# A change to a kernel

A Trainium2 kernel in raw Bass. Each change is traced through the code before it is run; then its result is given, and at the end why.

## The inputs

From the reference program:

~~~python
kernel_name = 'mk_xattn_ffn_d4_seqx_r8_cc85b9'
~~~

The reference program's inputs, by name, type and shape:

~~~text
x: float32 [32, 64, 128]
ctx_1024: float32 [32, 64, 128]
mask_Bx1xSxS2_ik0: int32 [32, 1, 64, 64]
L0_ffn_w1: float32 [512, 128]
L0_ffn_conv_w: float32 [512, 1, 3]
L0_ffn_conv_b: float32 [512]
L0_ffn_w2: float32 [128, 512]
L1_xattn_Wk: float32 [128, 128]
L1_xattn_Wq: float32 [128, 128]
L1_xattn_Wv: float32 [128, 128]
L1_xattn_Wu: float32 [128, 128]
L1_xattn_bu: float32 [128]
L1_ffn_Wg: float32 [128, 8]
L1_ffn_bg: float32 [8]
L1_ffn_W1: float32 [8, 128, 512]
L1_ffn_b1: float32 [8, 512]
L1_ffn_W2: float32 [8, 512, 128]
L1_ffn_b2: float32 [8, 128]
L2_xattn_Wq: float32 [16, 128, 8]
L2_xattn_Wk: float32 [16, 128, 8]
L2_xattn_Wv: float32 [16, 128, 8]
L2_xattn_Wo: float32 [128, 128]
L2_xattn_bo: float32 [128]
L2_ffn_phi: float32 [128, 64, 32]
L2_ffn_W: float32 [64, 128, 128]
L2_ffn_b: float32 [64, 128]
L3_xattn_Wq: float32 [128, 128]
L3_xattn_bq: float32 [128]
L3_xattn_Wk: float32 [128, 128]
L3_xattn_bk: float32 [128]
L3_xattn_Wv: float32 [128, 128]
L3_xattn_bv: float32 [128]
L3_xattn_Wo: float32 [128, 128]
L3_xattn_bo: float32 [128]
L3_ffn_proj_w: float32 [6, 128]
L3_ffn_anchors: float32 [6, 6]
L3_ffn_routing_temp: float32 []
L3_ffn_w1: float32 [6, 128, 64]
L3_ffn_w2: float32 [6, 64, 128]
~~~

## The kernel

This version passes the check below. Parts that the changes do not touch are left out, as marked.

~~~python
from contextlib import ExitStack
import concourse.bass as bass
from concourse import mybir
F32 = mybir.dt.float32
BF16 = mybir.dt.bfloat16
I32 = mybir.dt.int32
ALU = mybir.AluOpType
ACT = mybir.ActivationFunctionType
AX = mybir.AxisListType
B, S, D = 32, 64, 128
N = B * S
T = N // 128
G = 4
TILES = 39
# ... lines 15 to 22 left out
        self.nc, self.name, self.ctx, self.own = nc, name, ExitStack(), []
# ... lines 24 to 38 left out
class Norm:
    def __init__(self, nc, core, st, name, banks, by_quarters=False):
        self.nc, self.core, self.banks, self.by_quarters = nc, core, banks, by_quarters
# ... lines 42 to 69 left out
        out, own = self.rows(g) if self.by_quarters else (self.core.xnT[:, 512 * g:512 * g + 512], self.banks[g])
# ... lines 71 to 84 left out
        out, own = self.rows(g) if self.by_quarters else (self.core.xnT[:, 512 * g:512 * g + 512], self.banks[g])
        self.nc.scalar.activation(out, own, ACT.Copy).then_inc(self.xnT_a, 1)
    def turn(self, pe, g):
        for k in range(4):
            pe.wait_ge(self.xn_v if k < 2 else self.xn_a, 2 * g + k % 2 + 1)
            last = self.nc.tensor.transpose(self.banks[g][:, 128 * k:128 * k + 128], self.core.xn[:, 4 * g + k, :], self.core.ident[:])
        last.then_inc(self.turned_done, 1)
    def ready(self, pe, g):
        pe.wait_ge(self.xnT_a if g < G // 2 else self.xnT_v, g % 2 + 1)
class Queries:
    def __init__(self, nc, core, st, w, norm, banks, kT, own_values, values, ring):
        self.nc, self.core, self.w, self.norm, self.banks = nc, core, w, norm, banks
# ... lines 97 to 124 left out
        own = self.own_values[rows].rearrange("p (t b m d) -> p b t m d", b=2, m=8, d=8)
        for b in range(2):
            copy(apart[rows, :, :, b, g, :], own[:, b]).then_inc(self.zeroed, 1)
    def spread(self, t):
        return spread_heads(self.nc, self.core, self.kT, self.ring[t % 4], t)
def spread_heads(nc, core, kT, out, t):
    own = kT[:, 128 * t:128 * t + 128].unsqueeze(1).broadcast_to([128, 8, 128])
# ... lines 132 to 135 left out
def first_norm(nc, core, name):
    x = core.x
    with Step(nc, name) as st:
# ... lines 139 to 178 left out
        def _(pe):
            pe.wait_ge(core.loaded["consts"], core.consts_count)
            for g in range(G):
                norm.turn(pe, g)
INVERSE = float(0x7EF311C3)
def warp(nc, core):
# ... lines 185 to 187 left out
    with Step(nc, "warp") as st:
# ... lines 189 to 220 left out
        core.bit_meanvar = core.gates[:].rearrange("p t e -> p (t e)")[:, 0:2 * T].rearrange("p (t n) -> p t n", n=2)
# ... lines 222 to 417 left out
        def _(dve):
            dve.wait_ge(core.loaded["bit"], 32)
            for n in range(2):
                nc.vector.tensor_reduce(sums[:, n:n + 1], core.bit_in[:, n, :], AX.X, ALU.add,
# ... lines 422 to 525 left out
def bit_ffn(nc, core):
    H, C = 512, 4
    x, xn = core.x, core.xn
    with Step(nc, "bit") as st:
# ... lines 530 to 581 left out
        def _(pe):
# ... lines 583 to 624 left out
            for t in range(T + 3):
# ... lines 626 to 633 left out
                if t == T + 1:
                    pe.wait_ge(h_done, T)
                    norm.turn(pe, 0)
            norm.turn(pe, 1)
            ask(0)
            norm.turn(pe, 2)
            ask(1)
            pe.wait_ge(inT_done, 3 * G)
            norm.turn(pe, 3)
# ... lines 643 to 696 left out
        def _(dve):
# ... lines 698 to 702 left out
            def quantise(g):
                dve.wait_ge(xn_v, g + 1)
                dve.wait_ge(xn_a, g + 1)
                nc.vector.tensor_reduce(in_peak[:, tiles(g)], xn[:, tiles(g), :], AX.X, ALU.max,
# ... lines 707 to 720 left out
            def measure(t):
                dve.wait_ge(h_done, t + 1)
                own = slice(t, t + 1)
                nc.vector.tensor_reduce(peak[:, own], h[t % 3][:], AX.X, ALU.max, apply_absolute_value=True).then_inc(peak_done, 1)
# ... lines 725 to 786 left out
def attend(nc, core, name, score, value, output, mix_scale, spread, keys, prepared, next_norm, sets=1, loads=(), read=None,
# ... lines 788 to 791 left out
    with Step(nc, name) as st:
# ... lines 793 to 810 left out
        both = [bank[:].rearrange("p n s -> p (n s)") for bank in scores]
# ... lines 812 to 819 left out
        def _(pool):
            def spread_keys(t):
                if t >= 4:
                    pool.wait_ge(score_done, t - 3)
                spread(keys[t % 4], t).then_inc(keys_done, 1)
# ... lines 825 to 838 left out
        def _(pe):
# ... lines 840 to 846 left out
            def turn(t, j, done, free):
                pe.wait_ge(share_done, t + 1)
                if t:
                    pe.wait_ge(free, t)
                for k in range(4):
                    m = 4 * j + k
                    last = nc.tensor.transpose(turned[j][:, k, :], prob[t % 4][:, 2 * m:2 * m + 2, :], core.ident[:])
                last.then_inc(done, 1)
# ... lines 855 to 870 left out
            for i in R:
# ... lines 872 to 881 left out
                if there(i - 2):
                    turn(i - 2, 0, turned_a, probT_a)
                    turn(i - 2, 1, turned_b, probT_b)
                if i == T + 3:
                    pe.wait_ge(prob_done, T)
                    norm.turn(pe, 0)
            norm.turn(pe, 1)
            norm.turn(pe, 2)
            for g in range(G):
                if g == 2:
                    pe.wait_ge(added, T)
                    keep_busy(nc, core, spare, 12)
                    norm.turn(pe, 3)
# ... lines 895 to 899 left out
        def _(act):
# ... lines 901 to 916 left out
            def take_turned(t, j, ready, done):
                act.wait_ge(ready, t + 1)
                if t >= 2:
                    act.wait_ge(mix_done, t - 1)
                nc.scalar.activation(probT[t % 2][:, 4 * j:4 * j + 4, :], turned[j][:], ACT.Copy).then_inc(done, 1)
            for i in R:
# ... lines 923 to 926 left out
                if there(i - 2):
                    take_turned(i - 2, 0, turned_a, probT_a)
                    take_turned(i - 2, 1, turned_b, probT_b)
# ... lines 930 to 949 left out
        def _(dve):
            def largest(t):
# ... lines 952 to 954 left out
                nc.vector.tensor_reduce(under[t % 2][:], scores[t % 2][:], AX.X, ALU.max, negate=True).then_inc(top_done, 1)
# ... lines 956 to 959 left out
            def sum_up(t):
                dve.wait_ge(prob_done, t + 1)
                nc.vector.tensor_reduce(total[t % 2][:], prob[t % 4][:], AX.X, ALU.add).then_inc(total_done, 1)
# ... lines 963 to 1019 left out
        own = own.rearrange("p (j h s) -> p h j s", j=2, h=H)
# ... lines 1021 to 1048 left out
def choose_two(nc, st, dve, act_half, done, logits, first, weights, E):
# ... lines 1050 to 1058 left out
    for i, src in enumerate((logits, rest)):
        nc.vector.tensor_reduce(top[:, i, :], src[:], AX.X, ALU.max).then_inc(step, 1)
# ... lines 1061 to 1065 left out
        nc.vector.tensor_reduce(rank[:], equal[:], AX.X, ALU.max).then_inc(step, 1)
# ... lines 1067 to 1090 left out
    core.moe_w1, core.moe_w2 = room("w1", [128, E, F]), room("w2", [128, E, C * D])
    core.sums = room("sums", [128, 2, 128], BF16)
    core.count, core.block_no, core.lane, core.spare_row = room("count", [128, 128]), room("block_no", [128, 2 * T]), room("lane", [128, 1]), room("spare_row", [128, TILES])
    core.moe_in = life.enter_context(nc.semaphore("moe_in"))
# ... lines 1095 to 1097 left out
def moe(nc, core):
    E, F, C, M = 8, 512, 4, 2 * T
# ... lines 1100 to 1103 left out
    with Step(nc, "expert") as st:
# ... lines 1105 to 1144 left out
        core.l2_values, core.l2_ring = values, [ring[:, 1024 * n:1024 * n + 1024] for n in range(4)]
        core.l2_queries = queries = Queries(nc, core, st, core.l2, norm, [bank[:] for bank in moved + down], core.early[:, 0:N],
                                            core.early[:, N:2 * N], values, core.l2_ring)
# ... lines 1148 to 1167 left out
        def _(pool):
# ... lines 1169 to 1184 left out
            queries.spread(0).then_inc(first_keys, 1)
# ... lines 1186 to 1192 left out
        def _(pe):
# ... lines 1194 to 1263 left out
            norm.turn(pe, 0)
            keep_busy(nc, core, spare, 10)
            norm.turn(pe, 1)
            pe.wait_ge(hiddenT_done, TILES)
            keep_busy(nc, core, spare, 10)
            norm.turn(pe, 2)
# ... lines 1270 to 1273 left out
            norm.turn(pe, 3)
# ... lines 1275 to 1327 left out
        def _(dve):
# ... lines 1329 to 1339 left out
            for k, src in enumerate((gates, rest)):
                done(nc.vector.tensor_reduce(top[:, k, :], src[:], AX.X, ALU.max))
                done(nc.vector.tensor_tensor(equal[:], src[:], wide(top[:, k, :]), ALU.is_equal))
                done(nc.vector.tensor_tensor(equal[:], equal[:], first, ALU.mult))
                done(nc.vector.tensor_reduce(best[:], equal[:], AX.X, ALU.max))
# ... lines 1345 to 1358 left out
            done(nc.vector.tensor_reduce(place[:].rearrange("p (k t) -> p k t", k=2), numbers[:], AX.X, ALU.add))
# ... lines 1360 to 1374 left out
            done(nc.vector.tensor_reduce(of_tile[:], past[:], AX.X, ALU.add))
            nc.vector.tensor_scalar_min(expert[:], of_tile[:], E - 1.0).then_inc(expert_done, 1)
            dve.wait_ge(row_done, 1)
            high, low = row_ps[:, 0:TILES], row_ps[:, TILES:2 * TILES]
            done(nc.vector.tensor_scalar(second[:], high, 128.0, None, ALU.mult))
# ... lines 1380 to 1470 left out
        return nc.tensor.matmul(out[:, 0:128], core.ones16[:], core.bias16[:, 1 if masked else 2, :], start=False, stop=True)
    attend(nc, core, name, score, lambda t, m: values[:, t, m], output, 1.0,
           lambda out, t: spread_heads(nc, core, queries.kT, out, t), queries.ring, 1 if masked else 4, next_norm, **read)
def l2_attention(nc, core):
    head_attention(nc, core, "l2", core.l2, True, core.l2_queries, "ln5")
def l3_attention(nc, core):
    E = 6
    def code_group(pe, g, bank):
        if g == 0:
            pe.wait_ge(core.loaded["code"], core.code_loads)
        for t in range(4 * g, 4 * g + 4):
            last = nc.tensor.matmul(bank[:, E * t:E * t + E], core.xnT[:, 128 * t:128 * t + 128], core.code_w[:], start=True, stop=True)
        return last
    def take_codes(act, bank):
        nc.scalar.activation(core.code[:], bank[:, 0:T * E].rearrange("p (t e) -> p t e", e=E), ACT.Tanh, scale=1.0 / 0.3)
    head_attention(nc, core, "l3", core.l3, False, core.l3_queries, "ln7", read=code_group, on_act=take_codes)
def soft_moe(nc, core):
    a = core.a
    I, SC, P4 = 8, 256, 4
    with Step(nc, "soft") as st:
        phi = core.phi
        W = [st.sb(f"W{p}", [128, 8, D]) for p in range(2)]
        bias = [st.sb(f"bias{p}", [128, 2, D]) for p in range(2)]
        spread = [core.l3_ring[:].rearrange("p (t s) -> p t s", t=T), st.sb("spread1", [128, T, SC])]
        comb = core.l3_values[:].rearrange("p (t s) -> p t s", t=T)
        combT = st.sb("combT", [128, 2, T, 128])
        high = st.sb("high", [128, 2, SC])
        tall = st.sb("tall", [128, SC])
        peak = st.sb("peak", [128, SC])
        low = st.sb("low", [128, 2, SC])
        part = st.sb("part", [128, SC])
        total = st.sb("total", [128, SC])
        inv = st.sb("inv", [128, SC])
        slots = [st.sb(f"slots{n}", [128, 2, 2, SC]) for n in range(3)]
        outs = [st.sb(f"outs{n}", [128, 2, 2, 2, D]) for n in range(3)]
        acc = st.sb("acc", [128, T, D])
        own = st.sb("own", [128, I, T])
        neg = st.sb("neg", [128, I, T])
        gap = st.sb("gap", [128, I, T])
        scale = st.sb("scale", [128, I, T])
        sums = st.sb("sums", [128, I, T])
        token = st.sb("token", [128, 3, T])
        slot_ps = [st.ps(f"slot_ps{h}", [128, 2, SC]) for h in range(2)]
        turn_ps = [st.ps(f"turn_ps{n}", [128, 2, 2, 128]) for n in range(2)]
        expert_ps = [st.ps(f"expert_ps{c}", [128, 2, 2, D]) for c in range(2)]
        mix_ps = st.ps("mix_ps", [128, 4, D])
        swap_ps = st.ps("swap_ps", [128, 2, SC])
        W_in = [st.sem(f"W_in{p}") for p in range(2)]
        logit_done, logit_taken = st.sem("logit_done"), st.sem("logit_taken")
        high_step, tall_done, tall_swapped, peak_done = (st.sem("high_step"), st.sem("tall_done"), st.sem("tall_swapped"),
                                                         st.sem("peak_done"))
        own_done, neg_done, gap_done, scale_done = st.sem("own_done"), st.sem("neg_done"), st.sem("gap_done"), st.sem("scale_done")
        comb_done, low_done, exp_done = st.sem("comb_done"), st.sem("low_done"), st.sem("exp_done")
        sum_step, part_done, part_swapped = st.sem("sum_step"), st.sem("part_done"), st.sem("part_swapped")
        total_done, inv_done, share_done = st.sem("total_done"), st.sem("inv_done"), st.sem("share_done")
        turn_done, turn_taken = st.sem("turn_done"), st.sem("turn_taken")
        slot_done, slot_taken = st.sem("slot_done"), st.sem("slot_taken")
        expert_done, expert_taken = st.sem("expert_done"), st.sem("expert_taken")
        mix_done, added = st.sem("mix_done"), st.sem("added")
        token_step, put_done = st.sem("token_step"), st.sem("put_done")
        flat = lambda bank: bank[:].rearrange("p a b -> p (a b)")
        flat4 = lambda bank: bank[:].rearrange("p a b s -> p (a b s)")
        norm = Norm(nc, core, st, "ln6", [flat4(turn_ps[0]), flat4(turn_ps[1]), flat(slot_ps[0]), flat(slot_ps[1])])
        kept = core.l1_asked[:].rearrange("p g h j k q -> p (g h j k q)")
        core.l3_queries = queries = Queries(nc, core, st, core.l3, norm, [flat(swap_ps), flat4(expert_ps[0]), flat4(expert_ps[1]), flat(mix_ps)],
                                            kept[:, 0:N], kept[:, N:2 * N], core.l3_values[:], [core.l3_ring[:, 1024 * n:1024 * n + 1024] for n in range(4)])
        block = st.block()
        quarter = lambda k: slice(4 * k, 4 * k + 4)
        wide = lambda v: v[:].unsqueeze(1).broadcast_to([128, 4, SC])
        @block.sync
        def _(sp):
            for i in range(I):
                if i >= 2:
                    sp.wait_ge(expert_done, 16 * (i - 1))
                    sp.wait_ge(expert_taken, 16 * (i - 1))
                for c in range(2):
                    sp.dma_start(W[i % 2][:, 4 * c:4 * c + 4, :], a["soft_W"][2 * i + c]).then_inc(W_in[i % 2], 16)
                    sp.dma_start(bias[i % 2][:, c, :], a["soft_b_rows"][2 * i + c]).then_inc(W_in[i % 2], 16)
        @block.tensor
        def _(pe):
# ... lines 1551 to 1556 stand in the diff
                    pe.wait_ge(logit_taken, 8)
                for tt in range(2):
                    t = 2 * k + tt
                    last = nc.tensor.matmul(slot_ps[k % 2][:, tt, :], core.xnT[:, 128 * t:128 * t + 128],
                                            phi[:, 2 * j:2 * j + 2, :], start=True, stop=True)
                last.then_inc(logit_done, 1)
            def swap_tall(j):
                pe.wait_ge(tall_done, j + 1)
                if j:
                    pe.wait_ge(peak_done, j)
                nc.tensor.matmul(swap_ps[:, 0, :], core.halves[:], tall[:], start=True, stop=True).then_inc(tall_swapped, 1)
            def swap_part(j):
                pe.wait_ge(part_done, j + 1)
                if j:
                    pe.wait_ge(total_done, j)
                nc.tensor.matmul(swap_ps[:, 1, :], core.halves[:], part[:], start=True, stop=True).then_inc(part_swapped, 1)
            def turn(i, k):
                pe.wait_ge(comb_done, 4 * i + k // 2 + 1)
                if 8 * i + k >= 2:
                    pe.wait_ge(turn_taken, 8 * i + k - 1)
                for c in range(2):
                    for tt in range(2):
                        last = nc.tensor.transpose(turn_ps[k % 2][:, c, tt, :], comb[:, 2 * k + tt, 128 * c:128 * c + 128],
                                                   core.ident[:])
                last.then_inc(turn_done, 1)
            def fill_slots(i, g):
                u = 8 * i + g
                pe.wait_ge(share_done, 4 * i + g // 2 + 1)
                if g:
# ... lines 1586 to 1591 stand in the diff
                        rows = slice(64 * h, 64 * h + 64)
                        last = nc.tensor.matmul(slot_ps[h][:, tt, :], core.xn[rows, t, :], spread[i % 2][rows, t, :],
                                                start=True, stop=True)
                last.then_inc(slot_done, 1)
            def experts(i, g, c):
                u = 8 * i + g
                if g == 0 and c == 0:
                    pe.wait_ge(W_in[i % 2], 64 * (i // 2 + 1))
                pe.wait_ge(slot_taken, u + 1)
                if u:
                    pe.wait_ge(expert_taken, 2 * u - 1 + c)
                for h in range(2):
                    for tt in range(2):
                        for j in range(4):
                            last = nc.tensor.matmul(expert_ps[c][32 * j:32 * j + 32, h, tt, :],
                                                    slots[u % 3][:, h, tt, 128 * c + 32 * j:128 * c + 32 * j + 32],
                                                    W[i % 2][:, 4 * c + j, :], start=True, stop=True, tile_position=(0, 32 * j))
                last.then_inc(expert_done, 1)
            def mix(i, g):
                u = 8 * i + g
                pe.wait_ge(expert_taken, 2 * u + 2)
                pe.wait_ge(turn_taken, 8 * i + g + 1)
                if u:
                    pe.wait_ge(added, u)
                for tt in range(2):
                    for c in range(2):
                        for h in range(2):
                            last = nc.tensor.matmul(mix_ps[64 * h:64 * h + 64, tt, :],
                                                    combT[:, c, 2 * g + tt, 64 * h:64 * h + 64], outs[u % 3][:, c, h, tt, :],
                                                    start=(c == 0), stop=(c == 1))
                last.then_inc(mix_done, 1)
            pe.wait_ge(core.loaded["phi"], 16)
            pe.wait_ge(core.loaded["halves"], 16)
            for k in range(8):
                logits(0, k)
            logits(1, 0)
            logits(1, 1)
            swap_tall(0)
            for k in range(2, 8):
                logits(1, k)
# ... lines 1632 to 1638 stand in the diff
                if i:
                    experts(i - 1, 7, 0)
                    experts(i - 1, 7, 1)
                    mix(i - 1, 6)
                    swap_part(i)
                if i and ahead:
                    logits(i + 1, 0)
# ... lines 1646 to 1657 stand in the diff
                        swap_tall(i + 1)
                    fill_slots(i, g)
                    experts(i, g - 1, 1)
                    if g >= 2:
                        mix(i, g - 2)
            experts(I - 1, 7, 0)
            experts(I - 1, 7, 1)
            mix(I - 1, 6)
            norm.turn(pe, 0)
            mix(I - 1, 7)
            norm.turn(pe, 1)
            norm.turn(pe, 2)
            queries.ask(pe, 0)
            pe.wait_ge(expert_taken, 16 * I)
            queries.ask(pe, 1)
            norm.turn(pe, 3)
            queries.ask(pe, 2)
            pe.wait_ge(added, 8 * I)
            queries.ask(pe, 3)
        @block.scalar
        def _(act):
            def take_logits(j, k):
                act.wait_ge(logit_done, 8 * j + k + 1)
                if j >= 2 and k == 0:
                    act.wait_ge(slot_done, 8 * (j - 1))
                nc.scalar.activation(spread[j % 2][:, 2 * k:2 * k + 2, :], slot_ps[k % 2][:], ACT.Copy).then_inc(logit_taken, 1)
            def take_turned(i, k):
                act.wait_ge(turn_done, 8 * i + k + 1)
                nc.scalar.activation(combT[:, :, 2 * k:2 * k + 2, :], turn_ps[k % 2][:], ACT.Copy).then_inc(turn_taken, 1)
            def take_slots(i, g):
                u = 8 * i + g
                act.wait_ge(slot_done, u + 1)
                if u >= 3:
                    act.wait_ge(expert_done, 2 * u - 4)
                for h in range(2):
                    last = nc.scalar.activation(slots[u % 3][:, h], slot_ps[h][:], ACT.Copy)
                last.then_inc(slot_taken, 1)
            def exp_comb(j, k):
                if j == 0:
                    act.wait_ge(own_done, 2 * k + 2)
                elif k == 0:
                    act.wait_ge(neg_done, j + 1)
                    act.wait_ge(turn_done, 8 * j)
                for t in range(4 * k, 4 * k + 4):
                    last = nc.scalar.activation(comb[:, t, :], spread[j % 2][:, t, :], ACT.Exp, bias=(neg if j else own)[:, j, t:t + 1],
                                                accum_out=sums[:, j, t:t + 1])
                last.then_inc(comb_done, 1)
            def exp_gap(j):
                act.wait_ge(gap_done, j)
                nc.scalar.activation(scale[:, j, :], gap[:, j, :], ACT.Exp).then_inc(scale_done, 1)
            def exp_spread(j, k):
                act.wait_ge(low_done, 4 * j + k + 1)
                nc.scalar.activation(spread[j % 2][:, quarter(k), :], spread[j % 2][:, quarter(k), :], ACT.Exp).then_inc(exp_done, 1)
            for k in range(8):
                take_logits(0, k)
            exp_comb(0, 0)
            exp_comb(0, 1)
            take_logits(1, 0)
            take_logits(1, 1)
            exp_comb(0, 2)
            exp_spread(0, 0)
            exp_comb(0, 3)
            exp_spread(0, 1)
            take_logits(1, 2)
            take_logits(1, 3)
            exp_spread(0, 2)
            exp_spread(0, 3)
            for k in range(4, 8):
                take_logits(1, k)
# ... lines 1727 to 1738 stand in the diff
                            exp_comb(i + 1, h)
                        if h == 0:
                            exp_gap(i + 1)
                        if 2 <= h < 6:
                            exp_spread(i + 1, h - 2)
                    elif g == 5:
                        norm.begin()
                        norm.deviate(act, 0)
                    elif g == 6:
                        norm.shift_rows(act, 0)
            norm.deviate(act, 1)
            norm.shift_rows(act, 1)
            norm.take_a(act, 0)
            norm.deviate(act, 2)
            norm.shift_rows(act, 2)
            norm.take_a(act, 1)
            norm.deviate(act, 3)
            norm.shift_rows(act, 3)
            queries.take_a(act, 0)
            queries.take_a(act, 2)
        @block.gpsimd
        def _(pool):
            def lower(j, k):
                pool.wait_ge(peak_done, j + 1)
                pool.wait_ge(comb_done, 4 * j + k + 1)
                nc.gpsimd.tensor_tensor(spread[j % 2][:, quarter(k), :], spread[j % 2][:, quarter(k), :], wide(peak),
                                        ALU.subtract).then_inc(low_done, 1)
            def share(j, k):
                pool.wait_ge(inv_done, j + 1)
                nc.gpsimd.tensor_tensor(spread[j % 2][:, quarter(k), :], spread[j % 2][:, quarter(k), :], wide(inv),
                                        ALU.mult).then_inc(share_done, 1)
            clear_released(nc, pool)
            for j in range(I):
                if j:
                    for k in range(4):
                        lower(j, k)
                    for k in range(4):
                        share(j, k)
                else:
                    pool.wait_ge(share_done, 1)
                    share(0, 1)
                    pool.wait_ge(tall_done, 2)
                    share(0, 2)
                    share(0, 3)
            pool.wait_ge(core.kept_in, 16)
            pool.wait_ge(turn_done, 8 * I)
            queries.lay_apart(pool)
            for t in range(4):
# ... lines 1787 to 1803 stand in the diff
                    dve.wait_ge(tall_swapped, j)
                nc.vector.tensor_tensor(tall[:], high[:, 0, :], high[:, 1, :], ALU.max).then_inc(tall_done, 1)
                dve.wait_ge(own_done, 8 * j + 8)
                if j:
                    nc.vector.tensor_tensor(neg[:, j, :], neg[:, j - 1, :], own[:, j, :], ALU.min).then_inc(neg_done, 1)
                    dve.wait_ge(neg_done, j + 1)
                    nc.vector.tensor_tensor(gap[:, j, :], neg[:, j, :], neg[:, j - 1, :], ALU.subtract).then_inc(gap_done, 1)
                else:
                    nc.vector.tensor_copy(neg[:, 0, :], own[:, 0, :]).then_inc(neg_done, 1)
            def take_peak(j):
                dve.wait_ge(tall_swapped, j + 1)
                if j:
                    dve.wait_ge(low_done, 4 * j)
                nc.vector.tensor_tensor(peak[:], tall[:], swap_ps[:, 0, :], ALU.max).then_inc(peak_done, 1)
            def lower_first(k):
                dve.wait_ge(peak_done, 1)
                dve.wait_ge(comb_done, k + 1)
                nc.vector.tensor_tensor(spread[0][:, quarter(k), :], spread[0][:, quarter(k), :], wide(peak),
                                        ALU.subtract).then_inc(low_done, 1)
            def share_first():
                dve.wait_ge(inv_done, 1)
                nc.vector.tensor_tensor(spread[0][:, quarter(0), :], spread[0][:, quarter(0), :], wide(inv),
                                        ALU.mult).then_inc(share_done, 1)
            def add_up(j, k):
                dve.wait_ge(exp_done, 4 * j + k + 1)
                for m in range(2):
                    here = spread[j % 2][:, 4 * k + 2 * m:4 * k + 2 * m + 2, :]
                    if k == 0 and m == 0:
                        if j:
                            dve.wait_ge(part_done, j)
                        dve_first.append(here)
                    elif k == 0:
                        nc.vector.tensor_tensor(low[:], dve_first[-1], here, ALU.add).then_inc(sum_step, 1)
                    else:
                        dve.wait_ge(sum_step, 7 * j + 2 * k + m - 1)
                        nc.vector.tensor_tensor(low[:], low[:], here, ALU.add).then_inc(sum_step, 1)
                if k == 3:
                    dve.wait_ge(sum_step, 7 * j + 7)
                    if j:
                        dve.wait_ge(part_swapped, j)
                    nc.vector.tensor_tensor(part[:], low[:, 0, :], low[:, 1, :], ALU.add).then_inc(part_done, 1)
            def invert(j):
                dve.wait_ge(part_swapped, j + 1)
                nc.vector.tensor_tensor(total[:], part[:], swap_ps[:, 1, :], ALU.add).then_inc(total_done, 1)
                dve.wait_ge(total_done, j + 1)
                if j:
                    dve.wait_ge(share_done, 4 * j)
                nc.vector.reciprocal(inv[:], total[:]).then_inc(inv_done, 1)
            def take_experts(i, g, c):
                u = 8 * i + g
                dve.wait_ge(expert_done, 2 * u + c + 1)
                if u >= 3:
                    dve.wait_ge(mix_done, u - 2)
                nc.vector.tensor_tensor(outs[u % 3][:, c].rearrange("p h t d -> p (h t) d"),
                                        expert_ps[c][:].rearrange("p h t d -> p (h t) d"),
                                        bias[i % 2][:, c, :].unsqueeze(1).broadcast_to([128, 4, D]),
                                        ALU.add).then_inc(expert_taken, 1)
            def add(i, g):
                u = 8 * i + g
                dve.wait_ge(mix_done, u + 1)
                if i == 0:
                    nc.vector.tensor_copy(acc[:, 2 * g:2 * g + 2, :], mix_ps[:, 0:2, :]).then_inc(added, 1)
                else:
                    if g == 0:
                        dve.wait_ge(scale_done, i)
                        dve.wait_ge(added, u)
                    for tt in range(2):
                        t = 2 * g + tt
                        last = nc.vector.scalar_tensor_tensor(acc[:, t, :], acc[:, t, :], scale[:, i, t:t + 1],
                                                              mix_ps[:, tt, :], ALU.mult, ALU.add)
                    last.then_inc(added, 1)
            def invert_tokens():
                dve.wait_ge(comb_done, 4 * I)
                dve.wait_ge(scale_done, I - 1)
                nc.vector.tensor_copy(token[:, 0, :], sums[:, 0, :]).then_inc(token_step, 1)
                for j in range(1, I):
                    dve.wait_ge(token_step, 2 * j - 1)
                    nc.vector.tensor_tensor(token[:, 1, :], token[:, 0, :], scale[:, j, :], ALU.mult).then_inc(token_step, 1)
                    dve.wait_ge(token_step, 2 * j)
                    nc.vector.tensor_tensor(token[:, 0, :], token[:, 1, :], sums[:, j, :], ALU.add).then_inc(token_step, 1)
                dve.wait_ge(token_step, 2 * I - 1)
                nc.vector.reciprocal(token[:, 2, :], token[:, 0, :]).then_inc(token_step, 1)
            def put(g):
                dve.wait_ge(token_step, 2 * I)
                dve.wait_ge(added, 8 * (I - 1) + g + 1)
# ... lines 1889 to 1896 left out
            for k in range(8):
                survey(0, k)
# ... lines 1899 to 1902 left out
            survey(1, 0)
            lower_first(2)
            add_up(0, 0)
            survey(1, 1)
            lower_first(3)
            add_up(0, 1)
            survey(1, 2)
            add_up(0, 2)
            survey(1, 3)
# ... lines 1912 to 1914 left out
            survey(1, 4)
            survey(1, 5)
            for i in range(I):
                ahead = i + 1 < I
# ... lines 1919 to 1923 left out
                if i and ahead:
                    survey(i + 1, 0)
                    survey(i + 1, 1)
                if i:
                    add(i - 1, 7)
                if i and ahead:
                    for k in range(2, 8):
                        survey(i + 1, k)
                    conclude(i + 1)
                if not ahead:
                    invert_tokens()
                for g in range(1, 8):
                    take_experts(i, g - 1, 0)
                    if g == (1 if i else 2) and ahead:
                        take_peak(i + 1)
                    if i == 0 and g == 1:
                        survey(1, 6)
                        survey(1, 7)
# ... lines 1942 to 1946 left out
                    if not ahead and g >= 3:
                        put(g - 3)
                    if not ahead and g in (4, 6):
                        survey_rows(range(2 * g - 8, 2 * g - 4))
                        norm.variances(dve, g // 2 - 2)
                    if not ahead and g in (5, 7):
                        norm.normalise(dve, g // 2 - 2)
                    h = g if i else g - 1
                    if ahead and h >= 4:
# ... lines 1956 to 1958 left out
            take_experts(I - 1, 7, 0)
            take_experts(I - 1, 7, 1)
            survey_rows(range(8, 10))
            add(I - 1, 6)
# ... lines 1963 to 1965 left out
            add(I - 1, 7)
# ... lines 1967 to 1976 left out
def code_moe(nc, core):
    E, HID, K, P, AHEAD = 6, 64, 6, 3, 12
    x, xnT = core.x, core.xnT
    there = lambda t: 0 <= t < T
    with Step(nc, "codex") as st:
        code, dot, logits = core.code, st.sb("dot", [128, T, E]), st.sb("logits", [128, T, E])
        both = st.sb("both", [128, T, E, K])
# ... lines 1984 to 2032 left out
        def _(dve):
# ... lines 2034 to 2041 left out
            nc.vector.tensor_reduce(dot[:], both[:], AX.X, ALU.add).then_inc(step, 1)
            dve.wait_ge(step, 5)
            nc.vector.tensor_scalar(logits[:], dot[:], 6.0, half[:, 0:1], ALU.subtract, ALU.mult).then_inc(step, 1)
            dve.wait_ge(step, 6)
            first = core.first6[:].unsqueeze(1).broadcast_to([128, T, E])
            share.append(choose_two(nc, st, dve, (gap_done, half_done), route_done, logits, first, core.code_route[:], E))
# ... lines 2048 to 2081 left out
    core.columns, core.batch_of = sb("columns", [128, S]), sb("batch_of", [128, 2, T])
    load("ways", core.columns[:], a["columns"])
    load("ways", core.batch_of[:], a["batch_of"])
    core.bit_mean = sb("bit_mean", [128, 2])
    core.tap_w = sb("tap_w", [128, 3, 512])
    core.bit_w2 = sb("bit_w2", [128, 512], BF16)
    core.bias_parts = sb("bias_parts", [65, 512], BF16)
    core.ones16 = sb("ones16", [65, 128], BF16)
    core.bias16 = sb("bias16", [65, 3, D], BF16)
    core.Wg, core.bg = sb("Wg", [128, 8]), sb("bg", [128, 8])
    core.first8, core.gates = sb("first8", [128, 8]), sb("gates", [128, T, 8])
# ... lines 2093 to 2114 left out
    core.head_of = sb("head_of", [128, 8])
    load("head_of", core.head_of[:], a["head_of"])
    core.mask = sb("mask", [128, T, S], I32)
    core.mask_bias = sb("mask_bias", [128, T * S], BF16)
# ... lines 2119 to 2123 left out
    core.parity, core.tile_of = sb("parity", [128, 2]), sb("tile_of", [128, 4])
    load("l1", core.parity[:], a["parity"])
    load("l1", core.tile_of[:], a["tile_of"])
    core.l1_xq = core.xnT[:].rearrange("p (q b k) -> p q b k", q=4, k=16)
    core.code_loads = 16 * 6
    core.code_w, core.code_temp = sb("code_w", [128, 6]), sb("code_temp", [128, 1])
    core.code_w1, core.code_w2 = sb("code_w1", [128, 384]), sb("code_w2", [128, 3, D])
    core.anchors, core.first6 = sb("anchors", [128, 6, 6]), sb("first6", [128, 6])
    core.code_route, core.code = sb("code_route", [128, T, 6]), sb("code", [128, T, 6])
# ... lines 2133 to 2136 left out
    core.halves = sb("halves", [128, 128])
    core.phi = sb("phi", [128, 16, 128])
# ... lines 2139 to 2212 left out
    core = Core()
# ... lines 2214 to 2216 left out
        core.x = sb("x_tok", [128, T, D])
        core.xflat = core.x[:].rearrange("p t d -> p (t d)")
        core.xn = sb("xn_tok", [128, T, D])
        core.xnT = sb("xnT", [128, N])
        core.ctxT = sb("ctxT", [128, N])
        core.ident = sb("ident", [128, 128])
        core.ones = sb("ones", [128, 128])
        core.eps = sb("eps", [128, 1])
        core.gathered = [life.enter_context(nc.semaphore(f"gathered{r}")) for r in range(8)]
        core.scattered = [life.enter_context(nc.semaphore(f"scattered{r}")) for r in range(8)]
        core.a = a
        core.loaded = {}
# ... lines 2229 to 2237 left out
        core.ident16 = sb("ident16", [128, 128], BF16)
        loads.append((core.ident16[:], a["ident16"], core.loaded["consts"]))
        core.zero = sb("zero", [128, 1])
        loads.append((core.zero[:], a["zero"], core.loaded["consts"]))
        core.consts_count = 80
        load("ctxT", core.ctxT[:], a["ctxT"])
        prepare(nc, core, sb, load)
        core.kept_life, core.l1_life = ExitStack(), ExitStack()
        core.l1_asked = core.kept_life.enter_context(nc.sbuf_tensor("l1_asked", [128, G, 8, 2, 16, 4], F32))
        core.kept_in = life.enter_context(nc.semaphore("kept_in"))
        core.kept_dram = nc.dram_tensor("kept", [128, 2 * N], F32, kind="Internal").ap()
        core.early = core.l1_life.enter_context(nc.sbuf_tensor("early", [128, 2 * N], F32))
        core.l1_keys = core.l1_life.enter_context(nc.sbuf_tensor("l1_keys", [128, G, 2, 8, 16, 4], F32))
        core.l1_values = core.l1_life.enter_context(nc.sbuf_tensor("l1_values", [128, B, 4, 2, 16], F32))
        early = sum(sem in [core.loaded[n] for n in ("x", "consts", "ctxT", "ways")] for dst, src, sem in loads)
        core.first_loads, core.late = loads[:early], loads[early:]
# ... lines 2254 to 2271 left out
        Step.ended.extend(core.loaded[n].num for n in ("ctx", "bit", "taps", "bias", "biases"))
# ... lines 2273 to 2299 left out
~~~

## The check

Each version is built for the chip and then run in the instruction-level simulator with its race detector on. The run must end, and the outputs must be finite and agree with the reference within bounds. A version can fail by a data race, a semaphore race, a deadlock, NaN or inf, wrong values, a read of memory that it has not written, or a refusal by the build. The simulator fills memory that was never written with NaN and refuses most reads of bytes that still belong to an earlier tile. The race detector takes semaphore waits and drains, with what follows from them, as order. Queue order serves between TensorE's matmuls and transposes, except in the row-tile case below; on another engine it does not order a compute instruction's write after an earlier compute instruction's read, whatever the distance. It also counts as data races, when nothing orders them, two engines on one PSUM bank and 32-partition quadrant, reads included; two matmuls from different row tiles of one tiling mode into one bank and quadrant; and two Pool instructions in which different Q7 cores both read or both write the same 16 partitions, the cores being counted from each operand's start partition. A wait on an engine's compute instruction covers its earlier compute instructions. Most reads of SBUF or PSUM bytes last written under another tensor's name are refused, padding included.

## Change 1, to the kernel above

~~~diff
--- before.py
+++ after.py
@@ -1551,6 +1551,8 @@
             def logits(j, k):
                 if k >= 2:
                     pe.wait_ge(logit_taken, 8 * j + k - 1)
+                    if j >= 2 and k >= 3:
+                        pe.wait_ge(high_step, 7 * j + k - 2)
                 elif j >= 2:
                     pe.wait_ge(slot_taken, 8 * (j - 1))
                 elif j == 1:
@@ -1586,6 +1588,8 @@
                     pe.wait_ge(slot_taken, u)
                 else:
                     pe.wait_ge(logit_taken, min(8 * i + 16, 8 * I))
+                    if 1 <= i < I - 1:
+                        pe.wait_ge(high_step, 7 * i + 14)
                 for tt in range(2):
                     t = 2 * g + tt
                     for h in range(2):
@@ -1632,7 +1636,7 @@
             turn(0, 0)
             turn(0, 1)
             swap_part(0)
-            for k in range(2, 8):
+            for k in range(2, 7):
                 turn(0, k)
             for i in range(I):
                 ahead = i + 1 < I
@@ -1646,12 +1650,12 @@
                     logits(i + 1, 1)
                 if i:
                     mix(i - 1, 7)
-                    if ahead:
-                        for k in range(2, 8):
-                            logits(i + 1, k)
-                    for k in range(8):
+                    for k in range(7):
+                        if ahead and k + 2 < 8:
+                            logits(i + 1, k + 2)
                         turn(i, k)
                 fill_slots(i, 0)
+                turn(i, 7)
                 for g in range(1, 8):
                     experts(i, g - 1, 0)
                     if g == (1 if i else 2) and ahead:
@@ -1727,12 +1731,16 @@
             for i in range(I):
                 ahead = i + 1 < I
                 if i and ahead:
-                    for k in range(8):
-                        take_logits(i + 1, k)
-                for k in range(8):
+                    take_logits(i + 1, 0)
+                    take_logits(i + 1, 1)
+                for k in range(7):
+                    if i and ahead and k + 2 < 8:
+                        take_logits(i + 1, k + 2)
                     take_turned(i, k)
                 for g in range(8):
                     take_slots(i, g)
+                    if g == 0:
+                        take_turned(i, 7)
                     if ahead:
                         h = g if i else g - 1
                         if 0 <= h < 4:
@@ -1787,17 +1795,25 @@
                 queries.spread(t)
         @block.vector
         def _(dve):
-            def survey(j, k):
-                dve.wait_ge(logit_taken, 8 * j + k + 1)
-                here = spread[j % 2][:, 2 * k:2 * k + 2, :]
-                nc.vector.tensor_reduce(own[:, j, 2 * k:2 * k + 2], here, AX.X, ALU.max, negate=True).then_inc(own_done, 1)
+            def heighten(j, k, own):
                 if k == 1:
                     if j:
                         dve.wait_ge(tall_done, j)
-                    nc.vector.tensor_tensor(high[:], spread[j % 2][:, 0:2, :], here, ALU.max).then_inc(high_step, 1)
+                    nc.vector.tensor_tensor(high[:], spread[j % 2][:, 0:2, :], own, ALU.max).then_inc(high_step, 1)
                 elif k:
                     dve.wait_ge(high_step, 7 * j + k - 1)
-                    nc.vector.tensor_tensor(high[:], high[:], here, ALU.max).then_inc(high_step, 1)
+                    nc.vector.tensor_tensor(high[:], high[:], own, ALU.max).then_inc(high_step, 1)
+            def survey(j, k):
+                here = spread[j % 2][:, 2 * k:2 * k + 2, :]
+                if j >= 2 and k:
+                    dve.wait_ge(logit_done, 8 * j + k + 1)
+                    if k == 1:
+                        dve.wait_ge(logit_taken, 8 * j + 1)
+                    heighten(j, k, slot_ps[k % 2][:])
+                dve.wait_ge(logit_taken, 8 * j + k + 1)
+                nc.vector.tensor_reduce(own[:, j, 2 * k:2 * k + 2], here, AX.X, ALU.max, negate=True).then_inc(own_done, 1)
+                if j < 2:
+                    heighten(j, k, here)
             def conclude(j):
                 dve.wait_ge(high_step, 7 * j + 7)
                 if j:
~~~

### Trace

1. The diff by hunks.
 - PE `logits`: for `j >= 2 and k >= 3`, adds a wait on `high_step` for `7 * j + k - 2`. Banks are `slot_ps[k % 2]`.
 - PE `fill_slots` at g == 0: for `1 <= i < I - 1`, adds a wait on `high_step` for `7 * i + 14`.
 - PE prologue: `turn(0, k)` runs for k = 2..6 instead of 2..7.
 - PE main loop: `logits(i + 1, k + 2)` alternates with `turn(i, k)` for k = 0..6. `turn(i, 7)` follows `fill_slots(i, 0)`. Banks are `slot_ps` and `turn_ps`.
 - ACT: `take_logits(i + 1, k + 2)` alternates with `take_turned(i, k)`. `take_turned(i, 7)` follows `take_slots(i, 0)`.
 - DVE `survey`: the `high` maximum moves into `heighten`. For `j >= 2` and k >= 1 it reads `slot_ps[k % 2][:]` after `logit_done`, before the wait on `logit_taken`.

2. Counts of `high_step`. `heighten` increments once per k = 1..7, hence 7 per j. After k of round j the count is 7j + k. `logits(2, 3)` waits for 14 + 1 = 15, which is `heighten(2, 1)`, the DVE reader of `slot_ps[1]` before k = 3 rewrites it. `logits(2, 7)` waits for 19, `heighten(2, 5)`, again the same bank. `logits(7, 7)` waits for 54 = 49 + 5. `logits(2, 2)` has no such wait. Its bank was last used by k = 0, which only ACT reads, since `if j >= 2 and k:` excludes k = 0, and `logit_taken` >= 17 covers that. Matmul against earlier DVE read is closed.

3. `fill_slots(i, 0)` at i = 1 waits for 21 = 14 + 7, all of round 2. At i = 6 it waits for 56 = 49 + 7, all of round 7. At i = 0 the next round is j = 1, whose `heighten` reads `spread`, not PSUM. At i = 7 there is no next round. These overwrites of `slot_ps` are ordered after DVE's reads.

4. Can the new order deadlock? Trip i = 1:
 - PE issues `logits(2, 0)`, `logits(2, 1)`, `mix(0, 7)`, `logits(2, 2)`, `turn(1, 0)`, `logits(2, 3)`, and so on.
 - ACT takes 0 and 1, then 2, turned 0, then 3, turned 1, in matching order.
 - DVE runs `survey(2, 0)`, `survey(2, 1)`, `add(0, 7)`, then `survey(2, 2)` onward. `survey(2, 1)` needs `logit_done` 18 and `logit_taken` 17, both available before PE's wait for 15. `add(0, 7)` needs `mix_done` 8, which PE gives before `logits(2, 2)`.
 - `turn(1, 0)` wants `comb_done` 5 and `turn_taken` 7. The latter is `take_turned(0, 6)`, issued in trip 0.
 No cycle appears here, and i = 6 has the same shape.

5. Where does the moved `turn(i, 7)` stand against ACT? `turn(1, 7)` wants `turn_taken` 8 + 7 - 1 = 14, which is `take_turned(1, 5)`. ACT's `take_turned(1, 7)` comes after `take_slots(1, 0)`, and `fill_slots(1, 0)` precedes `turn(1, 7)` on PE. `exp_comb(2, 0)` waits for `turn_done` 16, issued on PE before `experts(1, 0, 0)` and anything that needs it. `mix(1, 7)` wants `turn_taken` 16, which `take_turned(1, 7)` gives. For trip 0, `turn(0, 7)` follows `fill_slots(0, 0)`, and `exp_comb(1, 0)` is issued at g = 1, after `take_turned(0, 7)`. In the last trip i = 7, `ahead` is false, so only turns 0..6 run, then fill and turn 7. The order is consistent and `comb` is not overwritten early.

6. Operand legality of `heighten(j, k, slot_ps[k % 2][:])`. It is `tensor_tensor` on VectorE with `high` or `spread` in SBUF and one operand in PSUM. The Trainium skill's PSUM page allows one tensor input from PSUM. All shapes are [128, 2, 256]. For k = 1 the SBUF operand is `spread[j % 2][:, 0:2, :]`, written by `take_logits(j, 0)`, and `dve.wait_ge(logit_taken, 8 * j + 1)` covers it. The values equal the ACT copy. Data and legality are in order.

7. Who else touches the bank while DVE reads it? `slot_ps[h]` is [128, 2, 256] fp32, 2048 bytes per partition: one whole bank, all four quadrants. At j = 2, k = 1 the lines are, on ACT, `act.wait_ge(logit_done, 8 * j + k + 1)`, which is 18, then `nc.scalar.activation(spread[0][:, 2:4, :], slot_ps[1][:], ACT.Copy).then_inc(logit_taken, 1)`, raising `logit_taken` to 18. On DVE: `dve.wait_ge(logit_done, 18)`, `dve.wait_ge(logit_taken, 17)`, `dve.wait_ge(tall_done, 2)`, then `tensor_tensor(high, spread[0][:, 0:2, :], slot_ps[1][:], ALU.max)`. Does any wait put one before the other?
 - DVE's wait for 17 covers only `take_logits(2, 0)`. The wait for 18 stands after the read.
 - ACT between `take_logits(2, 0)` and `take_logits(2, 1)` has only the wait on `logit_done`. `take_logits` contains no wait on `high_step`.
 - The common producer is `logits(2, 1)`, which releases both readers.
 Nothing orders the pair. The Trainium skill's PSUM page says any two engines on one bank and quadrant collide, reads against reads included, and the check counts that as a data race.

8. A middle trip: j = 4, k = 4. ACT waits for `logit_done` 37 and reads `slot_ps[0]`. DVE waits for `logit_done` 37 and `high_step` 28 + 3 = 31, then reads `slot_ps[0]`. The `high_step` wait is DVE on DVE and says nothing of ACT. The ACT predecessor `take_turned(3, 1)` waits for `turn_done` and gives no edge from `heighten(4, 4)`. For k >= 2 the wait on `logit_taken` in the previous survey reaches 36 only, while this take raises it to 37. The last, j = 7, k = 7, is alike: `logit_done` 64 releases both. So it repeats for k = 1..7 in rounds 2..7.

9. Could PE's new waits create the order indirectly? `logits(2, 3)` waits on both the ACT take and the DVE read of `slot_ps[1]`, so both are before the rewrite. That orders each with PE, not with each other.

10. Weighing. Deadlock closes on the issue orders in steps 4 and 5, the overwrites close on the `high_step` counts, and values and operands are sound. The ACT and DVE reads of one `slot_ps` bank are unordered by any semaphore, first at j = 2, k = 1, whatever the schedule's timing. The race detector is expected to report a PSUM bank conflict there.

Verdict before the run: it fails with a data race (chance of passing: 3 in 100).

### Result

The version failed with a data race.

~~~text
PsumBankConflict: PSUM bank conflict (core 0): DVE READ(soft_slot_ps1) and the earlier Activation READ(soft_slot_ps1) both use PSUM bank 1, partitions 0-31, and nothing orders them: the earlier instruction is Activation instruction #630 and engine DVE is only synchronized with Activation instructions through #629.
Prior Instruction I-12970 : ACT Activation wait:S[soft_logit_done]>=18 out=[dt.float32@l3_ring_set+512:[[4096, 128], [1, 512]]] in=[dt.float32@soft_slot_ps1_set:[[512, 128], [1, 512]], 0, 1, 0] func=ActivationFunctionType.Copy  update:S[soft_logit_taken]++1
Current Instruction I-13968 : DVE TensorTensor wait:S[soft_tall_done]>=2 out=[dt.float32@soft_high_set:[[512, 128], [1, 512]]] in=[dt.float32@l3_ring_set:[[4096, 128], [1, 512]], dt.float32@soft_slot_ps1_set:[[512, 128], [1, 512]]] op=AluOpType.max  update:S[soft_high_step]++1
~~~

## Trying a fix

Step 7 found it: `logit_done` 18 frees both Activation #630, `take_logits(2, 1)`, and DVE's `heighten` on soft_slot_ps1, while `logit_taken` 17 syncs DVE only through #629. The repair must order every such pair; `survey` already waits for the matching take, only too late.

~~~diff
--- before.py
+++ after.py
@@ -1806,10 +1806,7 @@
             def survey(j, k):
                 here = spread[j % 2][:, 2 * k:2 * k + 2, :]
+                dve.wait_ge(logit_taken, 8 * j + k + 1)
                 if j >= 2 and k:
-                    dve.wait_ge(logit_done, 8 * j + k + 1)
-                    if k == 1:
-                        dve.wait_ge(logit_taken, 8 * j + 1)
                     heighten(j, k, slot_ps[k % 2][:])
-                dve.wait_ge(logit_taken, 8 * j + k + 1)
                 nc.vector.tensor_reduce(own[:, j, 2 * k:2 * k + 2], here, AX.X, ALU.max, negate=True).then_inc(own_done, 1)
                 if j < 2:
~~~

Each PSUM maximum now follows the ACT copy of its bank, and through it the matmul. The next ACT read of the bank follows a PE write that waits on `high_step`, in `logits` or `fill_slots`, so rounds 2 to 7 close. Counts stay unchanged. A cycle is unlikely, because no take waits for a maximum of its own bank. What remains is a fault in the new turn order that the conflict hid. Chance of passing: 90 in 100.

The patched version passed the check.

The run confirms the repair in the check; the patched version was not run on a chip. It cures the fault: the VectorE maximum now follows the ScalarE copy. It gives up reading the bank ahead of that copy. The forecast's "no take waits for a maximum of its own bank" is false: in rounds 2 to 7, from k = 3 on, the take waits, through its matmul, for maximum k - 2 there, without a cycle.

## Why change 1 failed

Rule, from the check and the PSUM page: two engines may not use one bank and 32-partition quadrant unordered, reads included. Before the change `survey` waited for `logit_taken` and read only `spread`, so VectorE did not touch the bank in the logits rounds.

A chip would be exposed too: the PSUM page measures this pairing as `PSUM_COLLISION`, with wrong data. This kernel on a chip: not run.

The trace in hindsight. The trace's forecast was right; step 7 decided it. The counts recounted in steps 2, 3 and 8 hold.

The patched version keeps PE's `high_step` waits and the moved `turn(i, 7)`, so its pass settles for the check the doubts on deadlock and bank rewrites closed in steps 2 to 5. The conflict in later rounds, step 8, follows from the same lines, but the message names only the first pair.

To carry over. When a second engine is made to read a PSUM bank that another engine already evacuates, check that the two reads are ordered with each other, by a wait or through a chain of waits, wherever they share a 32-partition quadrant; waits of each reader on the matmul, and of the next matmul on both, leave the two reads free to collide.
